# A change to a kernel

A Trainium2 kernel in raw Bass for eight cores. Each change is traced through the code before it is run; then its result is given, and at the end why.

## The inputs

The reference program's inputs, by name, type and shape, before any split over the cores:

~~~text
x: float32 [4, 512, 256]
ctx_1024: float32 [4, 1601, 256]
L0_attn_Wq: float32 [256, 256]
L0_attn_Wk: float32 [256, 256]
L0_attn_Wv: float32 [256, 256]
L0_attn_conv_q: float32 [256, 4]
L0_attn_conv_k: float32 [256, 4]
L0_attn_conv_v: float32 [256, 4]
L0_attn_Wb: float32 [256, 4]
L0_attn_fir_s: float32 [256, 3]
L0_attn_fir_m: float32 [256, 15]
L0_attn_fir_l: float32 [256, 64]
L0_attn_gW1: float32 [5376, 512]
L0_attn_gb1: float32 [512]
L0_attn_gW2: float32 [512, 20]
L0_attn_gb2: float32 [20]
L0_attn_log_tau: float32 [4]
L0_attn_eps_logit: float32 [4, 5]
L0_attn_norm_w: float32 [64]
L0_attn_Wo: float32 [256, 256]
L0_xattn_Wk: float32 [256, 256]
L0_xattn_Wv: float32 [256, 256]
L0_xattn_bv: float32 [256]
L0_xattn_Wq: float32 [256, 256]
L0_xattn_bq: float32 [256]
L0_xattn_Wo: float32 [256, 256]
L0_xattn_bo: float32 [256]
L0_ffn_w_gate: int32 [768, 256]
L0_ffn_w_up: int32 [768, 256]
L0_ffn_w_down: int32 [256, 768]
~~~

## The kernel

This version passes the check below. Parts that the changes do not touch are left out, as marked.

~~~python
from contextlib import ExitStack
import concourse.bass as bass
from concourse import mybir
F32 = mybir.dt.float32
I32 = mybir.dt.int32
ALU = mybir.AluOpType
ACT = mybir.ActivationFunctionType
AX = mybir.AxisListType
P = 128
CORES = 8
NB, L, D, H = 4, 512, 256, 4
DV = D // H
CT = D // P
W, Q = L, L // 2
OWN = W - Q
TW, TQ = W // P, Q // P
C = 64
G = P // C
C2, C4 = C // 2, C // 4
NQ = P // C2
TH = TW * H
STEPS = W // C
OWN_STEP = OWN // C
OWN_STEPS = STEPS - OWN_STEP
CONV_K = 4
FIRS = (3, 15, 64)
NF = len(FIRS)
FB = 8
BLK = Q // FB
WIN = 80
WPB = 4
NWIN = CT * BLK // WPB
NPATH = 5
DELTA, VALUE = 3, 4
NSTAT = 4
HF = 2 * D
HM = HF // P
ROWS = 8
W1_SLOTS = 2
W1_ADDS = 7
S_CTX = 1601
KV = [min(P, S_CTX - P * i) for i in range(-(-S_CTX // P))]
HID = 768
# ... lines 44 to 50 stand in the diff
FILL = {"statistics": 4, "turned statistics": 1, "mixture": 8, "x1": 2}
def sl(buf, p0, n, off, *dims):
    pitch = buf.ap[0][0]
    return bass.AP(buf.tensor, buf.offset + p0 * pitch + off, [[pitch, n]] + [[s, c] for s, c in dims])
# ... lines 55 to 58 left out
CONSTS = P + C + 5
CONV, GB1, GB2, TAU, EPS, NORM, BQ, BV = 0, 24, 28, 48, 52, 72, 73, 75
PARAMS = 77
def build(nc, a, out):
    with ExitStack() as ctx:
        arena = ctx.enter_context(nc.sbuf_tensor("arena", [P, WORDS], F32))
        psum = ctx.enter_context(nc.psum_tensor("psum", [P, 8, 512], F32))
# ... lines 66 to 75 left out
        def bank(i, p0, n, off, *dims):
            return sl(psv, p0, n, 512 * i + off, *dims)
        consts, expand, par = new(CONSTS), new(NPATH * P), new(PARAMS)
# ... lines 79 to 83 left out
        r2q, rq, eye2 = new(TQ * H), new(TQ * H), new(C)
        tau_t, tau_inv, eps_p, eps_keep = new(4 * H), new(H), new(H * NPATH), new(H)
        st = new(TQ * P)
        lg, pr, mx, sm, ms, rms = new(TQ * H * NPATH), new(TQ * H * NPATH), new(TQ * H), new(TQ * H), new(TQ * H), new(TQ * H)
# ... lines 88 to 91 left out
        bv_rep, w1_s = new(CT * P), new(HF)
        w1_part, w2_sb = new(NPATH * HF), new(HM * H * NPATH)
        PT, PH = H * NPATH * DV, NPATH * DV
        paths = new(TQ * PT)
        xT = new(CT * W)
        def path(t, first, count):
            tiles = range(TQ) if t is None else (t,)
            return sl(paths, 0, P, tiles[0] * PT + first * DV, (PH, len(tiles) * H), (DV, count), (1, DV))
# ... lines 100 to 106 stand in the diff
        PW = len(KV) * P
        p_sb, pT = new(TQ * PW, A), new(len(KV) * Q, A + TQ * PW)
        assert A + TQ * PW + len(KV) * Q <= top[0]
        B = top[0]
# ... lines 111 to 114 left out
        uw = new(TW * H * 2 * DV)
# ... lines 116 to 120 left out
        t32_sum, m1_next = (y_v[:, i * TH * C2:(i + 1) * TH * C2] for i in range(2))
# ... lines 122 to 124 left out
        hT = new(HM * Q, B + 3072)
# ... lines 126 to 131 left out
        w1_x, b_vo, bo_row = new(CT * HF), new(D), new(D)
# ... lines 133 to 142 left out
        warm, tap_diag = new(2 * P), new(CONV_K * P)
        warm_set, s_x = sem("warm_set"), [sem(f"x{c}_loaded") for c in range(CT)]
        s_wk, s_wv, s_wq = sem("wk_loaded"), sem("wv_loaded"), sem("wq_loaded")
        s_par, s_const, s_wb, s_expand = sem("params_loaded"), sem("consts_loaded"), sem("wbeta_loaded"), sem("expand_loaded")
        par_dve, par_act = sem("par_dve"), sem("par_act")
# ... lines 148 to 150 left out
        q_tap, q_conv, q_silu, q_squared, qss_mm, rq_step, rq_rooted = (
# ... lines 152 to 154 left out
        k_turned, k_kept, v_turned, v_own, kb_ready, vb_ready = (
# ... lines 156 to 158 left out
        fir_mm, fir_act, fir_dve, fir_sent = sem("fir_mm"), sem("fir_act"), sem("fir_dve"), sem("fir_sent")
        v_kept, v_conv_mm = sem("v_kept"), sem("v_conv_mm")
        made = sem("made")
        SCRATCH_SET, ZEROS_SET, ST_SET, DIAGS, EYE2_MADE = 1, 2, 3, 3 + CONV_K, 4 + CONV_K
# ... lines 163 to 166 left out
        m1n_mm, m1n_kept, m2n_mm, u_all_ready = sem("m1n_mm"), sem("m1n_kept"), sem("m2n_mm"), sem("u_all_ready")
        local_mm, loc_ready = sem("local_mm"), sem("loc_ready")
        uw_mm, uw_act, uw_dve = sem("uw_mm"), sem("uw_act"), sem("uw_dve")
        trans_mm, trans_ready, chain_mm, state_ready = sem("trans_mm"), sem("trans_ready"), sem("chain_mm"), sem("state_ready")
        q_less_mm, q_less_ready, o_local_mm, o_mm, o_ready = (
            sem("q_less_mm"), sem("q_less_ready"), sem("o_local_mm"), sem("o_mm"), sem("o_ready"))
        w1_in = [sem(f"w1_in{i}") for i in range(NPATH)]
        w1_add, w1x_in, w2_in, w1s_mm, w1s_ready = (
# ... lines 175 to 181 stand in the diff
            sem("mix_step"), sem("mixed"), sem("mix_sq"), sem("mix_ss"), sem("mix_root"), sem("mix_inv"), sem("mix_done"))
        on_mm, on_kept = sem("on_mm"), sem("on_kept")
        wo_in, wo_scaled, wo_mm, x_own_in = sem("wo_in"), sem("wo_scaled"), sem("wo_mm"), sem("x_own_in")
# ... lines 185 to 199 left out
        PGROUPS = [(4 * g, min(4, len(KV) - 4 * g)) for g in range(-(-len(KV) // 4))]
# ... lines 201 to 204 left out
        def p_views(n):
            t, g = divmod(n, NP)
            g0, count = PGROUPS[g]
# ... lines 208 to 214 left out
        def conv_y(n):
            proj, ct, size, _ = conv_parts(n)
            return (y_k, y_v, y_q)[proj][:, ct * size:(ct + 1) * size]
        def conv_dst(n):
            proj, ct, size, _ = conv_parts(n)
            return (kT, vT, qT)[proj][:, ct * size:(ct + 1) * size]
        def conv_w(n, k):
            proj, ct, _, _ = conv_parts(n)
# ... lines 223 to 230 left out
        def send_fir(queue, t):
            n = BLK // TQ
            for h in range(H):
                queue.dma_start(sl(paths, 0, P, t * PT + h * PH, (1, NF * DV)),
                                sl(fir, BLK * h + n * t, n, 0, (NF * DV, FB), (1, NF * DV))).then_inc(fir_sent, 16)
        def load_w1(queue, p):
# ... lines 237 to 263 stand in the diff
            load_w1(sp, 0)
            sp.dma_start(expand, a["expand"]).then_inc(s_expand, 16)
            load_w1(sp, 1)
            def load_taps(ct):
                n = P * FB * NF
                sp.dma_start(sl(taps, 0, WIN, ct * n, (1, n)), a["taps"][:, ct * n:(ct + 1) * n]).then_inc(taps_in, 16)
            load_taps(0)
            load_taps(1)
            sp.wait_ge(m2_mm, 1)
            sp.wait_ge(w1_add, W1_ADDS)
            load_w1(sp, 2)
            sp.wait_ge(w1_add, 2 * W1_ADDS)
# ... lines 276 to 278 left out
            sp.wait_ge(w1_add, 3 * W1_ADDS)
            load_w1(sp, 4)
            sp.wait_ge(fir_act, FGROUPS // 2)
# ... lines 282 to 349 left out
        def _(act):
# ... lines 351 to 354 left out
            def load_table(function):
                i = next(tables)
                act.activation(scratch[:, i:i + 1], scratch[:, 0:1], function)
# ... lines 358 to 380 left out
            act.activation(eps_p, par[:, EPS:EPS + H * NPATH], ACT.Tanh, scale=0.5).then_inc(par_act, 1)
            act.wait_ge(projected, 4)
            act.activation(conv_y(3), bank(PROJ_BANK[3], 0, P, 0, (1, W)), ACT.Copy).then_inc(v_kept, 1)
            def keep_win(w):
                ct, b = divmod(w, NWIN // CT)
                act.wait_ge(win_mm, w + 1)
                act.activation(sl(win, 0, WIN, ct * P * BLK + b * WPB, (BLK, P), (1, WPB)),
                               bank(WIN_BANK[w % 2], 0, WIN, 0, (1, P), (P, WPB)), ACT.Copy).then_inc(win_kept, 1)
            act.wait_ge(v_conv_mm, 1)
            act.activation(conv_dst(3), bank(PROJ_BANK[3], 0, P, 0, (1, W)), ACT.Silu).then_inc(silu_done, 1)
            for n in (4, 5):
                act.wait_ge(projected, n + 1)
                act.activation(conv_y(n), q_src(n, 0), ACT.Copy, scale=conv_w(n, CONV_K - 1)).then_inc(q_tap, 1)
            for i in range(2):
                act.wait_ge(k_turned, i + 1)
                act.activation(k_tok[:, i * 2 * D:(i + 1) * 2 * D], bank(4 + i, 0, P, 0, (1, 2 * D)), ACT.Copy).then_inc(k_kept, 1)
# ... lines 397 to 424 stand in the diff
            def keep_fir(u):
                act.wait_ge(fir_mm, u + 1)
                src, dst = fir_views(u)
# ... lines 428 to 461 stand in the diff
            act.activation(pr, lg, ACT.Exp).then_inc(exp_done, 1)
            load_table(ACT.Sqrt)
            for i, w in enumerate((w_qk, w_vo)):
                act.wait_ge(fold_mm, i + 1)
                act.activation(w, bank(6 + i, 0, P, 0, (1, 512)), ACT.Copy).then_inc(fold_kept, 1)
            act.wait_ge(fold_mm, 3)
            act.activation(bqk, bank(5, 0, P, 0, (1, CT)), ACT.Copy).then_inc(fold_kept, 1)
            def square_mix(t):
                act.wait_ge(mixed, t + 1)
                act.activation(sq_mix[:, t * D:(t + 1) * D], mix[:, t * D:(t + 1) * D], ACT.Square).then_inc(mix_sq, 1)
# ... lines 472 to 483 left out
            def keep_qk(t):
                act.wait_ge(qk_mm, t + 1)
                for ct in range(CT):
                    act.activation(qk[:, ct * Q + t * P:ct * Q + (t + 1) * P], bank(QK_BANK[t], 0, P, ct * P, (1, P)), ACT.Identity,
                                   bias=bqk[:, ct:ct + 1]).then_inc(qk_kept, 1)
# ... lines 489 to 537 left out
            for n in range(TQ * FT):
# ... lines 539 to 543 left out
                act.activation(sl(sg, 0, P, n % SG * P, (1, P)), bank(FFN_BANK[n], 0, P, 0, (1, P)), ACT.Silu).then_inc(silu_g, 1)
            load_table(ACT.Sqrt)
            for t in range(TQ):
                root_ln(2 * TQ + t)
        @block.tensor
        def _(pe):
# ... lines 550 to 555 stand in the diff
                proj, ct, size, before = conv_parts(n)
                pe.wait_ge((s_wk, s_wv, s_wq)[proj], 16)
# ... lines 558 to 619 left out
            def windows(count):
                for w in range(done_win[0], done_win[0] + count):
                    ct, b = divmod(w, NWIN // CT)
# ... lines 623 to 625 left out
                        pe.wait_ge(silu_done, 4)
                    if w >= 2:
# ... lines 628 to 633 stand in the diff
                    last.then_inc(win_mm, 1)
                done_win[0] += count
            done_fir = [0]
            HALF = FCH // 2
            def filters(halves):
                for i in range(done_fir[0], done_fir[0] + halves):
                    u, half = divmod(i, 2)
                    if i == 0:
                        pe.wait_ge(win_kept, NWIN)
# ... lines 643 to 650 stand in the diff
                            last = pe.matmul(bank(FIR_BANK[u], BLK * h, BLK, j * FB * NF, (1, FB * NF)),
                                             sl(win, 0, WIN, c * BLK, (1, BLK)), sl(taps, 0, WIN, c * FB * NF, (1, FB * NF)),
                                             start=True, stop=True, skip_group_check=True)
# ... lines 654 to 661 stand in the diff
                last = pe.matmul(bank(4, C2 * q, C2, th * C4, (1, C4)), sl(a32, C2 * q, C2, th * C2, (1, C2)),
                                 sl(u32, C2 * q, C2, th * C2 + C4, (1, C4)), start=True, stop=True, skip_group_check=True)
# ... lines 664 to 667 left out
            for i in range(TH * NQ):
                th, q = divmod(i, NQ)
                last = pe.matmul(bank(4, C2 * q, C2, (TH + th) * C4, (1, C4)), sl(t32, C2 * q, C4, th * C2, (1, C2)),
                                 sl(m1, C2 * q, C4, th * C4, (1, C4)), start=True, stop=True, skip_group_check=True)
            last.then_inc(m2_mm, 1)
# ... lines 673 to 678 stand in the diff
                th, g = divmod(i, G)
                last = pe.matmul(bank(6, C * g, C2, th * C2, (1, C2)), sl(a_next, C * g + C2, C2, th * C2, (1, C2)),
# ... lines 681 to 686 stand in the diff
                th, g = divmod(i, G)
                last = pe.matmul(bank(4, C * g, C2, th * C2, (1, C2)), sl(t32_sum, C * g, C2, th * C2, (1, C2)),
                                 sl(m1_next, C * g, C2, th * C2, (1, C2)), start=True, stop=True, skip_group_check=True)
            last.then_inc(m2n_mm, 1)
            turn(vT, (2, 3), 7, v_turned)
            windows(NWIN - done_win[0])
# ... lines 693 to 701 left out
            def local_products(parity):
                pe.wait_ge(q_silu, 1)
                pe.wait_ge(win_kept, NWIN)
                pe.wait_ge(local_mm, parity)
                for h in range(parity, H, 2):
                    ct, p0 = by_head_pair(h)
                    for t in range(TQ):
                        for g in range(G):
                            last = pe.matmul(bank(5, C * g, C, (parity * TQ * CT + t * CT + ct) * C, (1, C)),
                                             sl(kT, p0, DV, ct * W + (TW - TQ + t) * P + g * C, (1, C)),
                                             sl(qT, p0, DV, ct * Q + t * P + g * C, (1, C)), start=True, stop=True,
                                             skip_group_check=True)
                last.then_inc(local_mm, 1)
            def states_within(t):
                pe.wait_ge(vb_ready, t // 2 + 1)
# ... lines 717 to 721 left out
                if t == 2:
                    pe.wait_ge(rq_step, 1)
                if t == 3:
                    pe.wait_ge(v_own, 1)
                for h in range(H):
# ... lines 727 to 741 stand in the diff
            pe.wait_ge(uw_act, 2)
            pe.wait_ge(uw_dve, 2)
            for n in range(1, STEPS - 1):
                t, r0 = chunk(n)
                i, at = trans_at(n)
                for h in range(H):
                    ct, p0 = by_head_pair(h)
                    last = pe.matmul(bank(i, p0, DV, at + ct * DV, (1, DV)), sl(uw, r0, C, uw_of(t, h, 1), (1, DV)),
                                     sl(k_tok, r0, C, t * D + h * DV, (1, DV)), start=True, stop=True, skip_group_check=True)
            last.then_inc(trans_mm, 1)
            for n in range(STEPS - 1):
                t, r0 = chunk(n)
                i, at = state_bank(n)
# ... lines 755 to 763 stand in the diff
                t, r0 = chunk(n)
                for h in range(H):
                    ct, p0 = by_head_pair(h)
                    last = pe.matmul(bank(4 + n % G, p0, DV, own_columns(n) + ct * C, (1, C)), sl(uw, r0, C, uw_of(t, h, 1), (1, DV)),
                                     sl(al_loc, r0, C, ((t - TW + TQ) * H + h) * C, (1, C)), start=True, stop=True,
                                     skip_group_check=True)
                return last
            def outputs_local(n):
                t, r0 = chunk(n)
                for h in range(H):
                    ct, _ = by_head_pair(h)
                    last = pe.matmul(bank(4 + h % 2, r0, C, 256 + own_columns(n) + ct * DV, (1, DV)),
                                     sl(al_loc, r0, C, ((t - TW + TQ) * H + h) * C, (1, C)), sl(uw, r0, C, uw_of(t, h, 0), (1, DV)),
                                     start=(n < OWN_STEP + G and ct == 0), stop=False, skip_group_check=True)
                return last
            def outputs_state(n):
                t, r0 = chunk(n)
                pe.wait_ge(state_ready, n)
                pe.wait_ge(o_local_mm, 1)
                for h in range(H):
                    ct, p0 = by_head_pair(h)
                    last = pe.matmul(bank(4 + h % 2, r0, C, 256 + own_columns(n) + ct * DV, (1, DV)),
                                     sl(qT, p0, DV, ct * Q + (n - OWN_STEP) * C, (1, C)), sl(state(n), p0, DV, ct * DV, (1, DV)),
                                     start=False, stop=True, skip_group_check=True)
                last.then_inc(o_mm, 1)
            def next_state(n):
                pe.wait_ge(state_ready, n)
                i, at = state_bank(n)
                for h in range(H):
                    ct, p0 = by_head_pair(h)
# ... lines 794 to 814 stand in the diff
                    m, k = divmod(i, CT)
                    if i == 0:
                        pe.wait_ge(w1x_in, 16)
                        pe.wait_ge(fir_act, FGROUPS // 2)
# ... lines 819 to 850 stand in the diff
            for t in range(TQ):
                last = pe.transpose(bank(7, 0, P, t * P, (1, P)), st[:, t * P:(t + 1) * P], ident)
            last.then_inc(st_mm, 1)
            keep_warm(6, FILL["turned statistics"])
# ... lines 855 to 861 stand in the diff
                pe.wait_ge(hid_act, m + 1)
                for t in range(TQ):
                    last = pe.matmul(bank(4, 0, P, t * H * NPATH, (1, H * NPATH)), hT[:, m * Q + t * P:m * Q + (t + 1) * P],
                                     sl(w2_sb, 0, P, m * H * NPATH, (1, H * NPATH)), start=(m == 0 and t == 0),
                                     stop=(m == HM - 1), skip_group_check=True)
            last.then_inc(lg_mm, 1)
            pe.wait_ge(fold_in, 64)
            def fold(i, x, y):
                for m in range(CT):
                    for k in range(CT):
                        last = pe.matmul(bank(6 + i, 0, P, m * D, (1, D)), sl(x, 0, P, k * D + m * P, (1, P)),
                                         sl(y, 0, P, k * D, (1, D)), start=(k == 0), stop=(k == CT - 1),
                                         skip_group_check=True)
# ... lines 875 to 998 left out
        def _(dve):
# ... lines 1000 to 1079 left out
            def scale_v(i):
                dve.wait_ge(v_turned, i + 1)
                dve.tensor_tensor(sl(vk, 0, P, uw_of(2 * i, 0, 0), (2 * DV, 2 * H), (1, DV)), bank((2, 7)[i], 0, P, 0, (DV, 2 * H), (1, DV)),
                                  sl(s1, 0, P, 2 * i * H, (1, 2 * H), (0, DV)), ALU.mult).then_inc(vb_ready, 1)
            def conv_q(n):
                first = 3 * (CONV_K - 2) + (n - 2 * CT) * (CONV_K - 2)
                dve.wait_ge(q_tap, n - 2 * CT + 1)
                for k in range(1, CONV_K):
                    if k > 1:
                        dve.wait_ge(tap_step, first + k - 1)
                    dve.scalar_tensor_tensor(out=conv_y(n), in0=q_src(n, k), scalar=conv_w(n, CONV_K - 1 - k), in1=conv_y(n),
                                             op0=ALU.mult, op1=ALU.add).then_inc(tap_step if k < CONV_K - 1 else q_conv, 1)
            def mask_local():
                dve.wait_ge(local_mm, 2)
                n = TQ * CT
                dve.tensor_tensor(sl(al_loc, 0, P, 0, (C, 2), (2 * C, n), (1, C)), bank(5, 0, P, 0, (n * C, 2), (C, n), (1, C)),
                                  sl(consts, 0, P, M_INCL, (0, 2), (0, n), (1, C)), ALU.mult).then_inc(loc_ready, 1)
            dve.wait_ge(m1_mm, 1)
            dve.tensor_copy(m1, bank(4, 0, P, 0, (1, TH * C4))).then_inc(m1_kept, 1)
            dve.wait_ge(next_mm, 1)
# ... lines 1100 to 1121 stand in the diff
            dve.wait_ge(s_step, 4)
# ... lines 1123 to 1129 stand in the diff
            dve.wait_ge(rq_step, 1)
            dve.reciprocal(r2q, r2q).then_inc(rq_step, 1)
            def keep_uw(t):
                dve.wait_ge(uw_mm, UW_ORDER.index(t) + 1)
                dve.tensor_copy(uw[:, t * 512:(t + 1) * 512], bank(4 + t, 0, P, 0, (1, 512))).then_inc(uw_dve, 1)
            def keep_fir(u):
                dve.wait_ge(fir_mm, u + 1)
                src, dst = fir_views(u)
                dve.tensor_copy(dst, src).then_inc(fir_dve, 1)
            keep_uw(2)
            keep_fir(1)
# ... lines 1141 to 1217 stand in the diff
            def by_tile(x, n):
                return sl(x, 0, P, 0, (n, TQ), (1, n))
            def both(x, n, first=0):
                return sl(x, 0, P, first, (0, TQ), (1, n))
            def each(x):
                return sl(x, 0, P, 0, (1, TQ * H), (0, NPATH))
            dve.wait_ge(lg_mm, 1)
            dve.tensor_tensor(by_tile(lg, H * NPATH), bank(4, 0, P, 0, (H * NPATH, TQ), (1, H * NPATH)), both(par, H * NPATH, GB2),
                              ALU.add).then_inc(gate_step, 1)
            dve.wait_ge(gate_step, 1)
            dve.tensor_reduce(mx, lg3, AX.X, ALU.max).then_inc(gate_step, 1)
            dve.wait_ge(gate_step, 2)
            dve.tensor_tensor(lg3, lg3, each(mx), ALU.subtract).then_inc(gate_step, 1)
            dve.wait_ge(gate_step, 3)
            dve.wait_ge(par_dve, 7)
            dve.tensor_tensor(sl(lg, 0, P, 0, (H * NPATH, TQ), (NPATH, H), (1, NPATH)),
                              sl(lg, 0, P, 0, (H * NPATH, TQ), (NPATH, H), (1, NPATH)),
                              sl(tau_inv, 0, P, 0, (0, TQ), (1, H), (0, NPATH)), ALU.mult).then_inc(gate_step, 1)
            dve.wait_ge(exp_done, 1)
            dve.tensor_reduce(sm, pr3, AX.X, ALU.add).then_inc(gate_step, 1)
# ... lines 1238 to 1240 left out
            dve.tensor_tensor(by_tile(mx, H), by_tile(mx, H), both(eps_keep, H), ALU.mult).then_inc(gate_step, 1)
            dve.wait_ge(gate_step, 7)
            dve.tensor_tensor(pr3, pr3, each(mx), ALU.mult).then_inc(gate_step, 1)
# ... lines 1244 to 1362 left out
    h, kind = row // 32, row // 8 % NSTAT
    expand = np.zeros((P, NPATH, P), np.float32)
# ... lines 1365 to 1412 left out
~~~

## The check

Each version is built for the chip and then run in the instruction-level simulator with its race detector on. The run must end, and the outputs must be finite and agree with the reference within bounds. A version can fail by a data race, a semaphore race, a deadlock, NaN or inf, wrong values, a read of memory that it has not written, or a refusal by the build. The simulator fills memory that was never written with NaN and refuses most reads of bytes that still belong to an earlier tile.

## Change 1, to the kernel above

~~~diff
--- before.py
+++ after.py
@@ -44,7 +44,8 @@
 FT = HID // P
 SG = 4
 L2_EPS, LN_EPS = 1e-6, 1e-5
-WARM = 5
+WARM = 6
+FILLED_WINDOWS = (2, 8, 12)
 WORDS = 53200
 FCH = 16
 FGROUPS = DV // FCH
@@ -100,7 +101,7 @@
         A = top[0]
         y_k, y_v, qT, y_q = new(CT * W), new(CT * W), new(CT * Q), new(CT * Q)
         kT, vT, k_tok, vk = new(CT * W), new(CT * W), new(CT * W), new(2 * CT * W)
-        sq_fir, sq_o, sq_v = y_k, vk[:, 0:512], vk[:, 512:1024]
+        sq_fir, sq_o, sq_v = y_k, vk[:, 0:512], y_v[:, 0:512]
         sq_fir = sl(y_k, 0, P, 0, (1, TQ * H * NF * DV))
         mix, sq_mix = kT[:, 0:512], kT[:, 512:1024]
         onT, statsT = vT[:, 0:CT * Q], vT[:, CT * Q:CT * Q + Q]
@@ -175,7 +176,7 @@
             sem("w1_add"), sem("w1x_in"), sem("w2_in"), sem("w1s_mm"), sem("w1s_ready"))
         sq_ready, stat_sum, sqrt_st, st_mm, statsT_ready = (
             sem("sq_ready"), sem("stat_sum"), sem("sqrt_st"), sem("st_mm"), sem("statsT_ready"))
-        SQ_V, SQ_FIR, SQ_O, ALL_SUMS = 1, 2, 3, 6 + 3 * TQ
+        SQ_V, SQ_FIR, SQ_O, ALL_SUMS = 1, 2, 2, 3 + 6 * TQ
         hid_mm, hid_act, lg_mm = sem("hid_mm"), sem("hid_act"), sem("lg_mm")
         gate_step, exp_done = sem("gate_step"), sem("exp_done")
         mix_step, mixed, mix_sq, mix_ss, mix_root, mix_inv, mix_done = (
@@ -237,27 +238,28 @@
             s = p % W1_SLOTS
             queue.dma_start(sl(w1_raw, 0, P, s * ROWS * HF, (1, ROWS * HF)),
                             dr(a["gW1"], (D + p * ROWS * P) * HF, (ROWS * HF, P), (1, ROWS * HF))).then_inc(w1_in[p], 16)
-        FIR_BANK, WIN_BANK = (3, 0, 1, 2), (5, 3)
+        FIR_BANK, WIN_BANK = (3, 0, 2, 3), (5, 3)
         def fir_views(u):
             return (bank(FIR_BANK[u], 0, P, 0, (1, FB), (FB, NF), (FB * NF, FCH)),
                     sl(fir, 0, P, u * FCH, (NF * DV, FB), (DV, NF), (1, FCH)))
         def state(n):
             return states[:, (n - 1) * CT * DV:n * CT * DV]
         def state_bank(n):
-            return 6 + n % G, n // G * CT * DV
+            return (6 + n % G, n // G * CT * DV) if n else (0, 0)
         def trans_at(n):
             return 4 + n % G, (n - 1) // 2 * CT * DV
         def uw_of(t, h, w):
             return t * H * 2 * DV + h * 2 * DV + w * DV
         UW_ORDER = (0, 2, 3, 1)
+        HID_BANK, W1S_BANK = (0, 2, 3, 1), 1
         ON_BANK, WO_BANK, X1T_BANK, QK_BANK = (0, 4), (1, 5), (2, 6), (3, 7)
         FFN_BANK = (0, 1, 2, 4, 5, 6, 0, 1, 2, 3, 4, 5)
         block = ctx.enter_context(nc.Block())
         @block.sync
         def _(sp):
+            sp.dma_start(par, a["params"]).then_inc(s_par, 16)
             for ct in range(CT):
                 sp.dma_start(sl(xT, 0, P, ct * W, (1, W)), a["xT"][ct * P:(ct + 1) * P, :]).then_inc(s_x[ct], 16)
-            sp.dma_start(par, a["params"]).then_inc(s_par, 16)
             sp.dma_start(sl(w_beta, 0, P, 0, (H, CT), (1, H)),
                          a["Wb"].rearrange("(c p) n -> p c n", p=P)).then_inc(s_wb, 16)
             sp.dma_start(consts, a["consts"]).then_inc(s_const, 16)
@@ -397,28 +399,36 @@
             load_table(ACT.Sqrt)
             act.wait_ge(s_step, 2)
             act.activation(rn, r2, ACT.Sqrt).then_inc(rooted, 1)
-            for w in range(6):
+            for w in range(4):
                 keep_win(w)
+            load_table(ACT.Silu)
+            keep_win(4)
+            keep_win(5)
             act.wait_ge(m1n_mm, 1)
             act.activation(sl(m1_next, 2 * C2, C2, 0, (1, TH * C2)), bank(6, 2 * C2, C2, 0, (1, TH * C2)), ACT.Copy
                            ).then_inc(m1n_kept, 1)
             keep_win(6)
+            act.wait_ge(q_conv, 2)
+            act.activation(qT, y_q, ACT.Silu).then_inc(q_silu, 1)
             keep_win(7)
             act.wait_ge(made, ZEROS_SET)
             act.wait_ge(m2n_mm, 1)
             act.activation(sl(u_all, 2 * C2, C2, 3 * C2, (P, TH), (1, C2)), bank(4, 2 * C2, C2, 0, (C2, TH), (1, C2)), ACT.Copy
                            ).then_inc(u_all_ready, 1)
-            for w in range(8, 14):
-                keep_win(w)
-            load_table(ACT.Silu)
-            act.wait_ge(q_conv, 2)
-            act.activation(qT, y_q, ACT.Silu).then_inc(q_silu, 1)
-            for w in range(14, NWIN):
+            for w in range(8, NWIN):
                 keep_win(w)
             act.wait_ge(q_silu, 1)
             act.activation(y_q, qT, ACT.Square).then_inc(q_squared, 1)
             act.wait_ge(vb_ready, 2)
             act.activation(path(None, VALUE, 1), bank(7, 0, P, 0, (DV, TQ * H), (1, DV)), ACT.Copy).then_inc(v_own, 1)
+            act.wait_ge(v_own, 1)
+            act.activation(sq_v, path(None, VALUE, 1), ACT.Square).then_inc(sq_ready, 1)
+            load_table(ACT.Exp)
+            act.wait_ge(par_dve, 1)
+            act.activation(tau_t[:, H:2 * H], tau_t[:, 0:H], ACT.Exp, scale=-1.0).then_inc(par_act, 1)
+            act.wait_ge(par_act, 2)
+            act.activation(tau_t[:, 2 * H:3 * H], tau_t[:, H:2 * H], ACT.Ln, bias=1.0).then_inc(par_act, 1)
+            load_table(ACT.Sqrt)
             def keep_uw(t):
                 act.wait_ge(uw_mm, UW_ORDER.index(t) + 1)
                 act.activation(uw[:, t * 512:(t + 1) * 512], bank(4 + t, 0, P, 0, (1, 512)), ACT.Copy).then_inc(uw_act, 1)
@@ -428,34 +438,27 @@
                 act.activation(dst, src, ACT.Copy).then_inc(fir_act, 1)
             keep_fir(0)
             keep_uw(0)
+            act.wait_ge(rq_step, 2)
+            act.activation(rq, r2q, ACT.Sqrt).then_inc(rq_rooted, 1)
             keep_uw(3)
             keep_fir(2)
-            act.wait_ge(uw_mm, TW)
-            act.activation(sq_v, path(None, VALUE, 1), ACT.Square).then_inc(sq_ready, 1)
             act.wait_ge(fir_act, FGROUPS // 2)
             act.wait_ge(fir_dve, FGROUPS // 2)
             send_fir(act, 1)
-            load_table(ACT.Exp)
-            act.wait_ge(par_dve, 1)
-            act.activation(tau_t[:, H:2 * H], tau_t[:, 0:H], ACT.Exp, scale=-1.0).then_inc(par_act, 1)
-            act.wait_ge(par_act, 2)
-            act.activation(tau_t[:, 2 * H:3 * H], tau_t[:, H:2 * H], ACT.Ln, bias=1.0).then_inc(par_act, 1)
-            load_table(ACT.Sqrt)
-            act.wait_ge(rq_step, 2)
-            act.activation(rq, r2q, ACT.Sqrt).then_inc(rq_rooted, 1)
             act.wait_ge(fir_sent, 16 * TQ * H)
             act.activation(sq_fir, path(None, 0, NF), ACT.Square).then_inc(sq_ready, 1)
-            act.wait_ge(o_ready, 2)
-            act.activation(sq_o, path(None, DELTA, 1), ACT.Square).then_inc(sq_ready, 1)
+            for t in range(TQ):
+                act.wait_ge(o_ready, 2 * (t + 1))
+                act.activation(sq_o[:, t * D:(t + 1) * D], path(t, DELTA, 1), ACT.Square).then_inc(sq_ready, 1)
             act.wait_ge(w1s_mm, 1)
-            act.activation(w1_s, bank(3, 0, P, 0, (1, HF)), ACT.Copy).then_inc(w1s_ready, 1)
+            act.activation(w1_s, bank(W1S_BANK, 0, P, 0, (1, HF)), ACT.Copy).then_inc(w1s_ready, 1)
             act.wait_ge(stat_sum, ALL_SUMS)
             act.activation(sl(st, 0, P, 3, (32, TQ * H), (NSTAT, NPATH)), sl(st, 0, P, 1, (32, TQ * H), (NSTAT, NPATH)), ACT.Sqrt
                            ).then_inc(sqrt_st, 1)
             load_table(ACT.Gelu)
             for m in range(HM):
                 act.wait_ge(hid_mm, m + 1)
-                act.activation(hT[:, m * Q:(m + 1) * Q], bank(m, 0, P, 0, (1, Q)), ACT.Gelu, bias=par[:, GB1 + m:GB1 + m + 1]
+                act.activation(hT[:, m * Q:(m + 1) * Q], bank(HID_BANK[m], 0, P, 0, (1, Q)), ACT.Gelu, bias=par[:, GB1 + m:GB1 + m + 1]
                                ).then_inc(hid_act, 1)
             load_table(ACT.Exp)
             act.wait_ge(gate_step, 4)
@@ -550,6 +553,10 @@
             def keep_warm(into, times=1):
                 for _ in range(times):
                     pe.matmul(bank(into, 0, P, 0, (1, 2 * P)), warm[:, 0:P], warm, start=True, stop=True, skip_group_check=True)
+            def fill(into, times=1):
+                for _ in range(times):
+                    pe.matmul(bank(into, 0, P, 0, (1, 4 * P)), warm[:, 0:P], sl(warm, 0, P, 0, (0, 2), (1, 2 * P)), start=True,
+                              stop=True, skip_group_check=True)
             pe.wait_ge(warm_set, 1)
             keep_warm(5, WARM)
             def project(n):
@@ -628,6 +635,8 @@
                         pe.wait_ge(win_kept, w - 1)
                     if b == 0:
                         pe.wait_ge(silu_done, 3 + ct)
+                    if w in FILLED_WINDOWS:
+                        fill(WIN_BANK[w % 2])
                     for i in range(WPB):
                         first = OWN + FB * (b * WPB + i + 1) - WIN
                         last = pe.transpose(bank(WIN_BANK[w % 2], 0, WIN, i * P, (1, P)), sl(vT, 0, P, ct * W + first, (1, WIN)), ident)
@@ -643,8 +652,10 @@
                         pe.wait_ge(taps_in, 16 * CT)
                     if u == 1:
                         pe.wait_ge(q_conv, 2)
+                    if u == 2:
+                        pe.wait_ge(vb_ready, 1)
                     if u == 3:
-                        pe.wait_ge(vb_ready, 1)
+                        pe.wait_ge(fir_act, 1)
                     for j in range(half * HALF, (half + 1) * HALF):
                         for h in range(H):
                             c = h * DV + u * FCH + j
@@ -654,8 +665,24 @@
                     if half:
                         last.then_inc(fir_mm, 1)
                 done_fir[0] += halves
+            done_w1s = [0]
+            def sum_statistics(count):
+                for i in range(done_w1s[0], done_w1s[0] + count):
+                    p, half = divmod(i, 2)
+                    if i == 0:
+                        pe.wait_ge(s_expand, 16)
+                        pe.wait_ge(q_conv, 1)
+                    if half == 0:
+                        pe.wait_ge(w1_add, W1_ADDS * (p + 1))
+                    last = pe.matmul(bank(W1S_BANK, 0, P, half * D, (1, D)), sl(expand, 0, P, p * P, (1, P)),
+                                     sl(w1_part, 0, P, p * HF + half * D, (1, D)), start=(i == 0), stop=(p == NPATH - 1),
+                                     skip_group_check=True)
+                    if i == 2 * NPATH - 1:
+                        last.then_inc(w1s_mm, 1)
+                done_w1s[0] += count
             windows(2)
             pe.wait_ge(k_kept, 1)
+            fill(4, 2)
             pe.wait_ge(u32_ready, 1)
             for i in range(TH * NQ):
                 th, q = divmod(i, NQ)
@@ -673,6 +700,7 @@
             pe.wait_ge(t_lanes, 4)
             turn(vT, (0, 1), 2, v_turned)
             windows(2)
+            sum_statistics(2)
             pe.wait_ge(a_next_ready, 2)
             pe.wait_ge(u32_done, 1)
             for i in range(TH * G):
@@ -681,6 +709,7 @@
                                  sl(u32, C * g + C2, C2, th * C2, (1, C2)), start=True, stop=True, skip_group_check=True)
             last.then_inc(m1n_mm, 1)
             windows(2)
+            sum_statistics(2)
             pe.wait_ge(t32_done, 1)
             pe.wait_ge(m1n_kept, 2)
             for i in range(TH * G):
@@ -727,15 +756,20 @@
                     last = pe.matmul(bank(4 + t, 0, P, h * 2 * DV, (1, 2 * DV)), sl(u_all, 0, P, (t * H + h) * P, (1, P)),
                                      sl(vk, 0, P, uw_of(t, h, 0), (1, 2 * DV)), start=True, stop=True, skip_group_check=True)
                 last.then_inc(uw_mm, 1)
+            pe.wait_ge(q_conv, 2)
+            fill(0)
             filters(1)
             local_products(0)
             query_norms()
+            fill(0)
             filters(1)
             local_products(1)
             for t in UW_ORDER:
                 filters(1)
                 states_within(t)
             filters(2)
+            pe.wait_ge(fir_dve, 1)
+            fill(0)
             def chunk(n):
                 t, g = divmod(n, G)
                 return t, C * g
@@ -755,9 +789,10 @@
                 for h in range(H):
                     ct, p0 = by_head_pair(h)
                     last = pe.matmul(bank(i, p0, DV, at + ct * DV, (1, DV)), sl(k_tok, r0, C, t * D + h * DV, (1, DV)),
-                                     sl(uw, r0, C, uw_of(t, h, 0), (1, DV)), start=(n < G and ct == 0), stop=(n == 0),
+                                     sl(uw, r0, C, uw_of(t, h, 0), (1, DV)), start=(n <= G and ct == 0), stop=(n == 0),
                                      skip_group_check=True)
-            last.then_inc(chain_mm, 1)
+                if n in (0, STEPS - 2):
+                    last.then_inc(chain_mm, 1)
             def own_columns(n):
                 return (n - OWN_STEP) // G * CT * C
             def queries_less(n):
@@ -794,21 +829,6 @@
                     last = pe.matmul(bank(i, p0, DV, at + ct * DV, (1, DV)), sl(m_t, p0, DV, ((n - 1) * CT + ct) * DV, (1, DV)),
                                      sl(state(n), p0, DV, ct * DV, (1, DV)), start=False, stop=True, skip_group_check=True)
                 last.then_inc(chain_mm, 1)
-            done_w1s = [0]
-            def sum_statistics(count):
-                for i in range(done_w1s[0], done_w1s[0] + count):
-                    p, half = divmod(i, 2)
-                    if i == 0:
-                        pe.wait_ge(s_expand, 16)
-                        pe.wait_ge(fir_act, 1)
-                    if half == 0:
-                        pe.wait_ge(w1_add, W1_ADDS * (p + 1))
-                    last = pe.matmul(bank(3, 0, P, half * D, (1, D)), sl(expand, 0, P, p * P, (1, P)),
-                                     sl(w1_part, 0, P, p * HF + half * D, (1, D)), start=(i == 0), stop=(p == NPATH - 1),
-                                     skip_group_check=True)
-                    if i == 2 * NPATH - 1:
-                        last.then_inc(w1s_mm, 1)
-                done_w1s[0] += count
             done_hid = [0]
             def hidden_tokens(count):
                 for i in range(done_hid[0], done_hid[0] + count):
@@ -819,32 +839,36 @@
                         pe.wait_ge(fir_dve, FGROUPS // 2)
                     if m == HM - 1:
                         pe.wait_ge(w1s_ready, 1)
-                    pe.matmul(bank(m, 0, P, 0, (1, Q)), sl(w1_x, 0, P, k * HF + m * P, (1, P)), sl(xT, 0, P, k * W + OWN, (1, Q)),
+                    pe.matmul(bank(HID_BANK[m], 0, P, 0, (1, Q)), sl(w1_x, 0, P, k * HF + m * P, (1, P)), sl(xT, 0, P, k * W + OWN, (1, Q)),
                               start=(k == 0), stop=False, skip_group_check=True)
                 done_hid[0] += count
+            pe.wait_ge(trans_ready, 1)
+            pe.wait_ge(chain_mm, 2)
+            next_state(1)
+            queries_less(4)
+            queries_less(6)
             pe.wait_ge(trans_ready, 2)
-            next_state(1)
-            for n in (4, 6, 5, 7):
-                last = queries_less(n)
-            last.then_inc(q_less_mm, 1)
             next_state(2)
+            queries_less(5)
+            queries_less(7).then_inc(q_less_mm, 1)
+            next_state(3)
             sum_statistics(2)
-            next_state(3)
+            next_state(4)
             pe.wait_ge(q_less_ready, 2)
-            for n in (4, 6, 5, 7):
-                last = outputs_local(n)
-            last.then_inc(o_local_mm, 1)
-            next_state(4)
-            sum_statistics(2)
+            outputs_local(4)
+            outputs_local(6)
             next_state(5)
+            outputs_local(5)
+            outputs_local(7).then_inc(o_local_mm, 1)
             outputs_state(4)
             outputs_state(5)
             next_state(6)
+            sum_statistics(2)
             outputs_state(6)
+            outputs_state(7)
+            hidden_tokens((HM - 1) * CT)
             sum_statistics(2)
-            outputs_state(7)
-            sum_statistics(4)
-            hidden_tokens(HM * CT)
+            hidden_tokens(CT)
             keep_warm(6, FILL["statistics"])
             pe.wait_ge(stat_sum, ALL_SUMS)
             pe.wait_ge(sqrt_st, 1)
@@ -855,7 +879,7 @@
             pe.wait_ge(statsT_ready, 1)
             pe.wait_ge(w1s_ready, 1)
             for m in range(HM):
-                pe.matmul(bank(m, 0, P, 0, (1, Q)), sl(w1_s, 0, P, m * P, (1, P)), statsT, start=False, stop=True,
+                pe.matmul(bank(HID_BANK[m], 0, P, 0, (1, Q)), sl(w1_s, 0, P, m * P, (1, P)), statsT, start=False, stop=True,
                           skip_group_check=True).then_inc(hid_mm, 1)
             pe.wait_ge(w2_in, 16)
             for m in range(HM):
@@ -1100,22 +1124,20 @@
             join(1)
             join(3)
             conv_q(4)
-            conv_q(5)
             dve.wait_ge(m2_mm, 1)
             later = sl(u32, 0, P, C4, (C2, TH), (1, C4))
             dve.tensor_tensor(later, later, bank(4, 0, P, TH * C4, (C4, TH), (1, C4)), ALU.add).then_inc(u32_done, 1)
             dve.wait_ge(u32_done, 1)
             dve.transpose(t32_sum, u32).then_inc(t32_done, 1)
+            conv_q(5)
             def place(q):
                 dve.tensor_copy(sl(u_all, C2 * q, C2, C2 * q, (P, TH), (1, C2)), sl(u32, C2 * q, C2, 0, (C2, TH), (1, C2))
                                 ).then_inc(u_all_ready, 1)
+            dve.wait_ge(m1n_mm, 1)
+            dve.tensor_copy(sl(m1_next, 0, C2, 0, (1, TH * C2)), bank(6, 0, C2, 0, (1, TH * C2))).then_inc(m1n_kept, 1)
             dve.wait_ge(made, ZEROS_SET)
             place(0)
             place(1)
-            dve.wait_ge(m1n_mm, 1)
-            dve.tensor_copy(sl(m1_next, 0, C2, 0, (1, TH * C2)), bank(6, 0, C2, 0, (1, TH * C2))).then_inc(m1n_kept, 1)
-            place(2)
-            place(3)
             dve.wait_ge(rooted, 1)
             dve.wait_ge(beta_ready, 2)
             dve.tensor_tensor(s1, rn, beta, ALU.mult).then_inc(s_step, 1)
@@ -1123,7 +1145,35 @@
             dve.wait_ge(m2n_mm, 1)
             dve.tensor_copy(sl(u_all, 0, C2, C2, (P, TH), (1, C2)), bank(4, 0, C2, 0, (C2, TH), (1, C2))).then_inc(u_all_ready, 1)
             scale_v(0)
+            place(2)
+            place(3)
             scale_v(1)
+            def st_of(first, count, kind, t=None):
+                return sl(st, 0, P, (t or 0) * P + first * NSTAT + kind, (32, H if t is not None else TQ * H), (NSTAT, count))
+            def sums(first, count, t=None):
+                x = path(t, first, count)
+                dve.tensor_reduce(st_of(first, count, 0, t), x, AX.X, ALU.add).then_inc(stat_sum, 1)
+                dve.tensor_reduce(st_of(first, count, 2, t), x, AX.X, ALU.add, apply_absolute_value=True).then_inc(stat_sum, 1)
+            def fir_sum(t, absolute):
+                dve.wait_ge(fir_sent, 16 * TQ * H)
+                dve.tensor_reduce(st_of(0, NF, 2 if absolute else 0, t), path(t, 0, NF), AX.X, ALU.add,
+                                  apply_absolute_value=absolute).then_inc(stat_sum, 1)
+            def fir_squares(t):
+                dve.wait_ge(sq_ready, SQ_FIR)
+                n = H * NF * DV
+                dve.tensor_reduce(st_of(0, NF, 1, t), sl(y_k, 0, P, t * n, (NF * DV, H), (DV, NF), (1, DV)), AX.X, ALU.add
+                                  ).then_inc(stat_sum, 1)
+            dve.wait_ge(made, ST_SET)
+            dve.wait_ge(v_own, 1)
+            sums(VALUE, 1)
+            dve.wait_ge(sq_ready, SQ_V)
+            dve.tensor_reduce(st_of(VALUE, 1, 1), sl(sq_v, 0, P, 0, (DV, TQ * H), (DV, 1), (1, DV)), AX.X, ALU.add).then_inc(stat_sum, 1)
+            dve.wait_ge(par_act, 1)
+            dve.tensor_scalar(eps_p, eps_p, 0.1, 0.1, ALU.mult, ALU.add).then_inc(par_dve, 1)
+            dve.wait_ge(par_dve, 3)
+            dve.tensor_reduce(eps_keep, sl(eps_p, 0, P, 0, (NPATH, H), (1, NPATH)), AX.X, ALU.add).then_inc(par_dve, 1)
+            dve.wait_ge(par_dve, 4)
+            dve.tensor_scalar(eps_keep, eps_keep, -1.0, 1.0, ALU.mult, ALU.add).then_inc(par_dve, 1)
             dve.wait_ge(qss_mm, 1)
             dve.tensor_scalar(r2q, bank(6, 0, P, 0, (1, TQ * H)), L2_EPS, None, ALU.add).then_inc(rq_step, 1)
             mask_local()
@@ -1141,77 +1191,60 @@
             keep_uw(1)
             keep_fir(3)
             dve.wait_ge(made, EYE2_MADE)
-            dve.wait_ge(trans_mm, 1)
-            for n in (1, 2):
+            def keep_transitions(n):
                 i, _ = trans_at(n)
                 count = (STEPS - 2) // G * CT
                 dve.tensor_tensor(sl(m_t, 0, P, (n - 1) * CT * DV, (G * CT * DV, count // CT), (DV, CT), (1, DV)),
                                   bank(i, 0, P, 0, (CT * DV, count // CT), (DV, CT), (1, DV)),
                                   sl(eye2, 0, P, 0, (0, count // CT), (0, CT), (1, DV)), ALU.add).then_inc(trans_ready, 1)
             def keep_state(n):
-                dve.wait_ge(chain_mm, n)
+                dve.wait_ge(chain_mm, n + 1 if n > 1 else 1)
                 i, at = state_bank(n - 1)
                 dve.tensor_copy(state(n), bank(i, 0, P, at, (1, CT * DV))).then_inc(state_ready, 1)
+            def keep_outputs(t):
+                dve.wait_ge(o_mm, 2 * (t + 1))
+                for parity in range(2):
+                    dve.tensor_tensor(sl(paths, 0, P, t * PT + parity * PH + DELTA * DV, (2 * PH, CT), (1, DV)),
+                                      bank(4 + parity, 0, P, 256 + t * CT * DV, (DV, CT), (1, DV)),
+                                      sl(rq, 0, P, t * H + parity, (2, CT), (0, DV)), ALU.mult).then_inc(o_ready, 1)
+            def delta_sums(t):
+                dve.wait_ge(o_ready, 2 * (t + 1))
+                sums(DELTA, 1, t)
+            def delta_squares(t):
+                dve.wait_ge(sq_ready, SQ_O + t + 1)
+                dve.tensor_reduce(st_of(DELTA, 1, 1, t), sl(sq_o, 0, P, t * D, (DV, H), (DV, 1), (1, DV)), AX.X, ALU.add
+                                  ).then_inc(stat_sum, 1)
+            dve.wait_ge(trans_mm, 1)
+            keep_transitions(1)
             keep_state(1)
-            def st_of(first, count, kind, t=None):
-                return sl(st, 0, P, (t or 0) * P + first * NSTAT + kind, (32, H if t is not None else TQ * H), (NSTAT, count))
-            def sums(first, count):
-                x = path(None, first, count)
-                dve.tensor_reduce(st_of(first, count, 0), x, AX.X, ALU.add).then_inc(stat_sum, 1)
-                dve.tensor_reduce(st_of(first, count, 2), x, AX.X, ALU.add, apply_absolute_value=True).then_inc(stat_sum, 1)
-            def fir_sum(t, absolute):
-                dve.wait_ge(fir_sent, 16 * TQ * H)
-                dve.tensor_reduce(st_of(0, NF, 2 if absolute else 0, t), path(t, 0, NF), AX.X, ALU.add,
-                                  apply_absolute_value=absolute).then_inc(stat_sum, 1)
-            def fir_squares(t):
-                dve.wait_ge(sq_ready, SQ_FIR)
-                n = H * NF * DV
-                dve.tensor_reduce(st_of(0, NF, 1, t), sl(y_k, 0, P, t * n, (NF * DV, H), (DV, NF), (1, DV)), AX.X, ALU.add
-                                  ).then_inc(stat_sum, 1)
-            def square_sums(first, count, squares, ready):
-                dve.wait_ge(sq_ready, ready)
-                dve.tensor_reduce(st_of(first, count, 1), squares, AX.X, ALU.add).then_inc(stat_sum, 1)
-            def by_groups(x, count):
-                return sl(x, 0, P, 0, (count * DV, TQ * H), (DV, count), (1, DV))
-            dve.wait_ge(made, ST_SET)
-            dve.wait_ge(v_own, 1)
-            sums(VALUE, 1)
-            square_sums(VALUE, 1, by_groups(sq_v, 1), SQ_V)
-            dve.wait_ge(par_act, 1)
-            dve.tensor_scalar(eps_p, eps_p, 0.1, 0.1, ALU.mult, ALU.add).then_inc(par_dve, 1)
-            dve.wait_ge(par_dve, 3)
-            dve.tensor_reduce(eps_keep, sl(eps_p, 0, P, 0, (NPATH, H), (1, NPATH)), AX.X, ALU.add).then_inc(par_dve, 1)
-            dve.wait_ge(par_dve, 4)
-            dve.tensor_scalar(eps_keep, eps_keep, -1.0, 1.0, ALU.mult, ALU.add).then_inc(par_dve, 1)
+            keep_transitions(2)
+            keep_state(2)
             dve.wait_ge(par_act, 3)
             dve.tensor_tensor(tau_pos, tau_pos, tau_ln, ALU.add).then_inc(par_dve, 1)
             dve.wait_ge(par_dve, 6)
             dve.reciprocal(tau_inv, tau_pos).then_inc(par_dve, 1)
-            keep_state(2)
+            keep_state(3)
             dve.wait_ge(q_less_mm, 1)
             for g in range(G):
                 q = sl(qT, 0, P, g * C, (P, TQ), (Q, CT), (1, C))
                 dve.tensor_tensor(q, q, bank(4 + g, 0, P, 0, (CT * C, TQ), (C, CT), (1, C)), ALU.add).then_inc(q_less_ready, 1)
-            keep_state(3)
             keep_state(4)
+            keep_state(5)
             fir_sum(0, False)
-            keep_state(5)
+            keep_state(6)
+            dve.wait_ge(rq_rooted, 1)
+            keep_outputs(0)
             fir_sum(0, True)
-            keep_state(6)
+            keep_state(7)
             fir_sum(1, False)
-            keep_state(7)
             fir_sum(1, True)
-            dve.wait_ge(o_mm, OWN_STEPS)
-            dve.wait_ge(rq_rooted, 1)
-            for parity in range(2):
-                dve.tensor_tensor(sl(paths, 0, P, parity * PH + DELTA * DV, (PT, TQ), (2 * PH, CT), (1, DV)),
-                                  bank(4 + parity, 0, P, 256, (CT * DV, TQ), (DV, CT), (1, DV)),
-                                  sl(rq, 0, P, parity, (H, TQ), (2, CT), (0, DV)), ALU.mult).then_inc(o_ready, 1)
+            delta_sums(0)
+            keep_outputs(1)
             fir_squares(0)
             fir_squares(1)
-            dve.wait_ge(o_ready, 2)
-            sums(DELTA, 1)
-            square_sums(DELTA, 1, by_groups(sq_o, 1), SQ_O)
+            delta_squares(0)
+            delta_sums(1)
+            delta_squares(1)
             dve.wait_ge(st_mm, 1)
             dve.tensor_copy(statsT, bank(7, 0, P, 0, (1, Q))).then_inc(statsT_ready, 1)
             lg3, pr3 = sl(lg, 0, P, 0, (NPATH, TQ * H), (1, NPATH)), sl(pr, 0, P, 0, (NPATH, TQ * H), (1, NPATH))
~~~

### Trace

1. The diff, in order.
 - Constants: `WARM`, `FILLED_WINDOWS`.
 - `sq_v` moves from `vk` to `y_v`; `SQ_O` becomes 2 and `ALL_SUMS` becomes 3 + 6·TQ.
 - Banks: `FIR_BANK` (3,0,2,3), `state_bank(0)` = (0,0), new `HID_BANK` and `W1S_BANK` 1.
 - SP: `par` is loaded before `xT`.
 - ACT: the query Silu, the VALUE squares, the tau work and `rq` come earlier; the delta squares become per tile.
 - PE: `fill` is added (banks 5/3, 4, 0), FIR waits change, and `sum_statistics` starts among the windows. The chain increments `chain_mm` twice and starts at `n <= G`; the state/query/output tail is reordered.
 - DVE: `conv_q(5)`, the places, VALUE sums and eps work move. `keep_transitions` splits in two, and `keep_state` and the delta work are rescheduled.

2. `sq_v = y_v[:, 0:512]`. With TH = 16 and C2 = 32, `t32_sum` is also `y_v[:, 0:512]`. Could the Square overwrite it before PE reads it? ACT passes `act.wait_ge(m2n_mm, 1)` earlier in its own stream, and `m2n_mm` is the completion of the last matmul that reads `t32_sum`. The Square then follows `v_own`. Closed.

3. Counts. `sq_ready`: VALUE 1, FIR 2, delta tiles 3 and 4; `delta_squares(t)` waits 2 + t + 1 = 3, 4. `stat_sum`: VALUE 3, FIR sums 4, FIR squares 2, delta sums 4, delta squares 2, total 15 = 3 + 6·2. `par_dve`: the eps operations raise it to 3, 4, 5 and the tau operations to 6, 7, as the later `wait_ge(par_dve, 7)` expects. All agree.

4. FIR banks. Group 2 uses bank 2, which `scale_v(0)` reads; `pe.wait_ge(vb_ready, 1)` orders that. Group 3 reuses bank 3 of group 0, and `pe.wait_ge(fir_act, 1)` covers ACT's `keep_fir(0)`. Group 1 uses bank 0 after `q_conv` 2. Closed.

5. `sum_statistics` in bank 1. Its calls add to 2+2+2+2+2 = 10 = 2·NPATH, and only i = 9 increments `w1s_mm`. Its first call waits `q_conv` 1, which DVE gives after `conv_q(4)`, ahead of the `m2_mm` wait. The views of `q_src` and the instructions that raise `w1_add` are in left-out lines, so nothing is concluded from them. `HID_BANK[3]` is also bank 1, and it waits `w1s_ready`. Closed on the printed lines.

6. Chain starts. G = 2, STEPS = 8. n = 0 goes to bank 0, n = 1, 3, 5 to bank 7 and n = 2, 4, 6 to bank 6. `start=(n <= G and ct == 0)` starts n = 0, 1, 2, for both head halves (p0 = 0 and 64). The Trainium skill's PSUM page says a starting matmul clears the written bits of the whole bank on its quadrants. Does n = 2 clear another group's bits? Bank 6 now has n = 2 as its first group, so n = 4 and 6 find clear bits and overwrite. Bank 0 is freed by `pe.wait_ge(fir_dve, 1)` before `fill(0)` and n = 0. Closed.

7. `chain_mm`: 1 after n = 0, 2 after n = 6, then `next_state(k)` makes it k + 2. `keep_state(1)` waits 1; `keep_state(n)` waits n + 1, so `keep_state(2)` waits 3, from `next_state(1)`, and `keep_state(7)` waits 8, from `next_state(6)`. Consistent.

8. Transition split. `trans_at(n)` gives bank `4 + n % G`: n = 1, 3, 5 in bank 5 and n = 2, 4, 6 in bank 4, columns 0, 128, 256. `keep_transitions(1)` therefore reads bank 5, columns 0..383, and raises `trans_ready` to 1. `keep_transitions(2)` reads bank 4, columns 0..383, and raises it to 2. DVE's order is `keep_transitions(1)`, `keep_state(1)`, `keep_transitions(2)`, `keep_state(2)`.

9. PE's side: `pe.wait_ge(trans_ready, 1)`, `pe.wait_ge(chain_mm, 2)`, `next_state(1)`, `queries_less(4)`, `queries_less(6)`, and only then `pe.wait_ge(trans_ready, 2)`. `next_state(1)` reads `m_t` block 0, made from bank 5, so it is served. Which bank does `queries_less(4)` write? `bank(4 + n % G, p0, DV, own_columns(n) + ct * C, ...)`: 4 + 4 % 2 = bank 4. With OWN_STEP = 4, `own_columns(4)` = 0, so columns 0..127; `queries_less(6)` takes bank 4, columns 128..255. These are the columns that hold the transitions of n = 2 and n = 4, on the same partitions, still to be read by `keep_transitions(2)`.

10. Does any other wait order them? `next_state(1)` waits `state_ready` 1, raised by `keep_state(1)`, which DVE issues before `keep_transitions(2)`. The body of `queries_less` starts at `t, r0 = chunk(n)` right after its `def` and contains no wait. `chain_mm` is PE's own. `uw_act` and `uw_dve` precede the transition matmuls. So nothing between PE's `state_ready` 1 and its matmuls into bank 4 depends on completion of the bank 4 read. The removed order had `pe.wait_ge(trans_ready, 2)` ahead of all of them.

11. Does timing hide it? After `keep_state(1)` completes, DVE still has a [128, 384] PSUM read to run, while PE has four small `next_state(1)` matmuls before `queries_less(4)`. The Trainium skill's PSUM page says a TensorE write and a VectorE read of one bank and quadrant at once is a collision. The accesses also share bytes, and `start` overwrites them. An ordering check sees an unordered write after read on every schedule.

12. Remaining tail. `queries_less(5)` and `(7)` write bank 5 after `trans_ready` 2, which is safe. `outputs_local` shares banks 4 and 5 after `q_less_ready` 2, DVE's completed reads. `outputs_local(4)` and `(6)` touch both banks, with `start` for n = 4, 5 only at ct = 0: h = 0 goes to bank 4 and h = 1 to bank 5, with rows r0 = 0 or 64 by chunk, so each start covers its own quadrants once. `keep_outputs(0)` waits `o_mm` 2; does it collide with `outputs_state(6)` in banks 4 and 5? `outputs_state(6)` first waits `state_ready` 6, which `keep_state(6)` raises on DVE before `keep_outputs(0)`, so PE may write bank 4 on partitions 0..63 while DVE reads bank 4 on all partitions. No printed wait separates those either, although their columns differ (t = 0 against t = 1). A second bank conflict is thus open.

13. Weighing. Nothing found points to a build refusal or to a deadlock. The unordered `queries_less(4)`/`(6)` writes against `keep_transitions(2)` on bank 4 share bytes and have no semaphore between them; the `keep_outputs(0)` bank conflict comes later. The forecast is that the race detector reports an access to bank 4 first, before any values are compared.

Verdict before the run: it fails with a data race (chance of passing: 4 in 100).

### Result

The version failed with a data race.

~~~text
PsumBankConflict: PSUM bank conflict (core 0): PE WRITE(psum) and the earlier DVE READ(psum) both use PSUM bank 4, partitions 0-31, and nothing orders them: the earlier instruction is DVE instruction #97 and engine PE is only synchronized with DVE instructions through #96.
Prior Instruction I-1846 : DVE TensorTensor out=[dt.float32@arena_set+25946:[[53200, 128], [256, 3], [1, 128]]] in=[dt.float32@psum_set+2048:[[4096, 128], [1, 384]], dt.float32@arena_set+1034:[[53200, 128], [0, 3], [0, 2], [1, 64]]] op=AluOpType.add  update:S[trans_ready]++1
Current Instruction I-1259 :  PE Matmult out=[dt.float32@psum_set+2048:[[4096, 64], [1, 64]]] in=[dt.float32@arena_set+25306:[[53200, 64], [1, 64]], dt.float32@arena_set+23322:[[53200, 64], [1, 64]]] start_tensor_calc=True stop_tensor_calc=True tile_size=(64, 64) tile_position=(0, 0) 
~~~

## Trying a fix

Steps 8 to 10 found it: DVE #97 is `keep_transitions(2)`, the matmul is `queries_less(4)` in bank 4, and #96 is `keep_state(1)`. After `trans_ready` 1 only bank 5 is free, so queries 5 and 7 belong there. Step 12's `keep_outputs(0)` conflict needs `o_ready` 2.

~~~diff
--- before.py
+++ after.py
@@ -846,10 +846,10 @@
             pe.wait_ge(chain_mm, 2)
             next_state(1)
-            queries_less(4)
-            queries_less(6)
+            queries_less(5)
+            queries_less(7)
             pe.wait_ge(trans_ready, 2)
             next_state(2)
-            queries_less(5)
-            queries_less(7).then_inc(q_less_mm, 1)
+            queries_less(4)
+            queries_less(6).then_inc(q_less_mm, 1)
             next_state(3)
             sum_statistics(2)
@@ -865,4 +865,5 @@
             next_state(6)
             sum_statistics(2)
+            pe.wait_ge(o_ready, 2)
             outputs_state(6)
             outputs_state(7)
~~~

Bank 5 is written after its transition read and bank 4 after `trans_ready` 2. The final `q_less_mm` increment still follows all four query groups. The new `o_ready` wait needs only `o_mm` 2, `keep_state(6)` and `rq`, all fed by earlier PE work, so no cycle appears. No count changes. The remaining risk is a later conflict, hidden so far, in left-out lines or moved buffers. Chance of passing: 85 in 100.

The patched version passed the check.

The run confirms that the two edits together pass; the patched version was not run on a chip. The patch cures the fault: each query write follows its bank's transition read. It gives up the overlap of `keep_outputs(0)` with `outputs_state(6)`. The added `o_ready` wait closes step 12's conflict on the printed lines, but neither hunk was tested alone, so its need is not proven by a run.

## Why change 1 failed

The rule is in the message and on the Trainium skill's PSUM page: two engines on one bank and quadrant need a semaphore between them. Before the change, `pe.wait_ge(trans_ready, 2)` stood ahead of `next_state(1)` and all four `queries_less` calls, so both transition reads were complete before PE wrote query products into either bank.

A chip could be harmed: PE would overwrite transitions in the same columns that DVE still has to read, or collide with the read in the bank, which the page calls a hardware error with wrong data.

The trace in hindsight. Steps 8 to 10 decided it, and they hold.

Step 1 is false in "banks 5/3": `FILLED_WINDOWS = (2, 8, 12)` holds only even windows, so `fill(WIN_BANK[w % 2])` writes bank 5 alone; nothing later rests on it.

Step 5 left open what the left-out lines do with `q_src` and `w1_add`; the patched run reported no fault there. Step 12's second conflict, `keep_outputs(0)` against `outputs_state(6)` in banks 4 and 5, is not in the message, which names only the first. The patched version orders the two by `pe.wait_ge(o_ready, 2)`, so the conflict was not run by itself.

To carry over. When one wait for a two-part PSUM evacuation is split into a wait per part, list the bank and quadrants of each write moved ahead of the second wait, and check that the other engine's reads there are ordered before the write, by the part already awaited or by some other wait.
